# A change to a kernel

A Trainium2 kernel in raw Bass. Each change is traced through the code before it is run; then its result is given, and at the end why.

## The inputs

From the reference program:

~~~python
kernel_name = 'mk_metaformer_d1_conv_nchw512_d042e2'
~~~

The reference program's inputs, by name, type and shape:

~~~text
x: float32 [8, 512, 32, 32]
L0_conv_Wq: float32 [512, 512]
L0_conv_bq: float32 [512]
L0_conv_Wk: float32 [512, 512]
L0_conv_bk: float32 [512]
L0_conv_Wv: float32 [512, 512]
L0_conv_bv: float32 [512]
L0_conv_Wo: float32 [512, 512]
L0_conv_bo: float32 [512]
L0_ffn_gate_weight: float32 [512, 16]
L0_ffn_w1: float32 [16, 512, 512]
L0_ffn_b1: float32 [16, 512]
L0_ffn_w2: float32 [16, 512, 512]
L0_ffn_b2: float32 [16, 512]
~~~

## The kernel

This version passes the check below. Parts that the changes do not touch are left out, as marked.

~~~python
from contextlib import ExitStack
import concourse.bass as bass
from concourse import mybir
F32 = mybir.dt.float32
F32R = mybir.dt.float32r
U32 = mybir.dt.uint32
ACT = mybir.ActivationFunctionType
ALU = mybir.AluOpType
AX = mybir.AxisListType
P = 128
B, C, N = 8, 512, 1024
NT = N // P
KC = C // P
H, D = 8, 64
PAIRS = H // 2
E, FF = 16, 512
CAP = N // E * 2
EPS1, EPS2 = 1e-6, 1e-5
UP = 2 * NT
UNITS = PAIRS * UP
BLOCKS = UNITS // 2
QC = 2 * P
RING = NT + PAIRS * 4 + 2 * UNITS
def ring_norm(i):
    return i
def ring_proj(p, r):
    return NT + 4 * p + (2 * (UP * p - 2) if p else 0) + r
def ring_probs(u, c):
    return NT + 4 * min(PAIRS, (u + 2) // UP + 1) + 2 * u + c
def split_weights_dram(nc):
    wqk = nc.dram_tensor("wqk_split", [PAIRS, P, 4, KC, P], F32).ap()
    wv = nc.dram_tensor("wv_split", [P, 2, KC, C], F32).ap()
    return wqk, wv
EARLY_AT = [50, 52, 54, 55, 57, 59]
EARLY_BLOCK = [24, 25, 26, 26, 27, 28]
WRAP = [("norm", 0), ("root", 0), ("t", 4), ("norm", 1), ("n2", 0), ("t", 5), ("norm", 2), ("n2", 1),
        ("t", 6), ("norm", 3), ("n2", 2), ("t", 7), ("norm", 4), ("n2", 3), ("v", 0), ("root", 1), ("norm", 5),
        ("v", 1), ("n2", 4), ("norm", 6), ("v", 2), ("n2", 5), ("norm", 7), ("v", 3), ("n2", 6), ("v", 4),
        ("n2", 7), ("v", 5), ("v", 6), ("v", 7)]
RES_TILES = {5: [6, 7], 26: [0], 27: [1, 2], 28: [3, 4], 29: [5]}
def attention(nc, x, wT, b_row, b_col, gate, out, n2_dram, aff_dram, ident):
    wqk_dram, wv_dram = split_weights_dram(nc)
    rinv_rows = nc.dram_tensor("rinv_rows", [BLOCKS, QC], F32).ap()
    with ExitStack() as ctx:
        def sb(name, shape, dt=F32):
            return ctx.enter_context(nc.sbuf_tensor(name, shape, dt))
        def sem(name):
            return ctx.enter_context(nc.semaphore(name))
# ... lines 49 to 55 left out
        V = sb("V", [P, NT, PAIRS, 4, D], F32R)
        prob = sb("prob", [P, 2, N])
        tok = prob[:, :, :].rearrange("p a (s c) -> p (a s) c", c=C)
        PT = sb("PT", [P, 2, 2, NT, QC], F32R)
# ... lines 60 to 63 left out
        oT = sb("oT", [P, KC, N])
        spare = sb("spare", [P, 2, C])
        def res(i):
            return oT[:, i // 2, (i % 2) * C:(i % 2) * C + C] if i < 6 else spare[:, i - 6, :]
        affT = oT[0:E, KC - 1, :]
        Rs = sb("Rs", [P, 4, QC])
        oHL = sb("oHL", [P, 2, QC])
        oS2 = sb("oS2", [P, 2, QC])
        n2T = Rs[:, :, :].rearrange("p (a b) c -> p a (b c)", a=2).rearrange("p a (k t) -> p a k t", k=KC)
        bv_bc = sb("bv_bc", [P, C])
        bo_bc = sb("bo_bc", [P, C])
        bqk = sb("bqk", [P, 2, KC])
        gate_sb = sb("gate_sb", [P, KC, E])
        nmax = sb("nmax", [P, UNITS])
        rsum = sb("rsum", [P, UNITS])
        rinv = sb("rinv", [P, UNITS])
# ... lines 80 to 93 left out
        S = ctx.enter_context(nc.psum_tensor("S", [P, 2, N], F32))
        ring = ctx.enter_context(nc.psum_tensor("ring", [P, 2, 512], F32))
        O = ctx.enter_context(nc.psum_tensor("O", [P, 2, 512], F32))
# ... lines 97 to 108 left out
        x_in = [sem(f"x_in{i}") for i in range(2)]
        res_in = [sem(f"res_in{i}") for i in range(4)]
        rinv_out = sem("rinv_out")
        Rs_in = [sem(f"Rs_in{i}") for i in range(4)]
        wv_in = sem("wv_in")
        w0_in = sem("w0_in")
        wqk_in = sem("wqk_in")
# ... lines 116 to 137 left out
        rinv_done = sem("rinv_done")
        pv_done = sem("pv_done")
        o_copied = sem("o_copied")
        o_shift = sem("o_shift")
        o_sum = sem("o_sum")
        o_norm = sem("o_norm")
        os_hi = sem("os_hi")
        os_lo = sem("os_lo")
# ... lines 146 to 156 left out
        sp_passed, pool_passed = sem("sp_passed"), sem("pool_passed")
        dve_passed, pe_passed = sem("dve_passed"), sem("pe_passed")
        block = ctx.enter_context(nc.Block())
        def all_images(engine, image):
            with engine.Fori(0, B - 1) as b:
                image(b, False)
            image(B - 1, True)
        EARLY = 2 * (PAIRS - 1)
        QB = NT // 2
        PIECES = EARLY + QB
        def piece(j):
            if j < EARLY:
                return j // 2, slice(j % 2 * 512, j % 2 * 512 + 512)
            return PAIRS - 1, slice((j - EARLY) * QC, (j - EARLY) * QC + QC)
        def blocks_of_piece(j):
            if j < EARLY:
                return j // 2 * NT + QB + 2 * (j % 2) + 2
            return BLOCKS - QB + (j - EARLY) + 1
        def staged(j, h):
            if j == 0:
                return kd[:, h, :, :].rearrange("p l n -> p (l n)")
            return qs[:, :, :].rearrange("p a n -> p (a n)") if h == 0 else wqk[:, :, :, :].rearrange(
                "p w k c -> p (w k c)")
        def flat(ap):
            return ap.rearrange("p a n -> p (a n)")
        splits = [(flat(prob[:, :, :]), flat(PT[:, 0, 1, :, :]), flat(PT[:, 1, 1, :, :]), 1.0),
# ... lines 183 to 186 left out
        def _(sp):
            def load_x(j):
                for i in range(2):
                    sp.dma_start(xt[:, 4 * i:4 * i + 4, :],
                                 x[j, :, :].rearrange("(i p) c -> p i c", p=P)[:, 4 * i:4 * i + 4, :]
                                 ).then_inc(x_in[i], 16)
            def load_pair(p):
                sp.dma_start(wqk[:, :, :, :].bitcast(F32), wqk_dram[p]).then_inc(wqk_in, 16)
            def load_first_pair():
                sp.dma_start(w0.bitcast(F32), wqk_dram[0]).then_inc(w0_in, 16)
            def duplicate_k(j, p):
                for r in range(2):
                    sp.wait_ge(ring_lo, j * RING + ring_proj(p, r) + 1)
                    cols = slice(r * 512, r * 512 + 512)
                    for odd in range(2):
                        rows, other = slice(D * odd, D * odd + D), slice(D * (1 - odd), D * (1 - odd) + D)
                        sp.dma_start(kd[other, odd, :, cols].bitcast(F32),
                                     kd[rows, odd, :, cols].bitcast(F32)).then_inc(k_dup, 16)
            load_x(0)
            raw = prob[:, :, :].rearrange("p a n -> p (a n)").rearrange("p (k c) -> p k c", k=KC)
            sp.dma_start(raw, wT[2]).then_inc(wv_raw_in, 16)
            sp.dma_start(bqk[:, :, :], b_col).then_inc(consts_in, 16)
            sp.dma_start(bv_bc[:, :], b_row[2:3, :].broadcast_to([P, C])).then_inc(consts_in, 16)
            sp.dma_start(bo_bc[:, :], b_row[3:4, :].broadcast_to([P, C])).then_inc(consts_in, 16)
            sp.dma_start(gate_sb[:, :, :], gate).then_inc(consts_in, 16)
            for j in range(2):
# ... lines 213 to 217 left out
            for p in range(PAIRS):
# ... lines 219 to 223 left out
                for j in range(2):
                    for h in range(2):
                        half = staged(j, h).bitcast(F32).rearrange("p (k c) -> p k c", k=KC)
                        sp.dma_start(wqk_dram[p, :, 2 * j + h, :, :],
                                     half[:, :, p * P:(p + 1) * P]).then_inc(w_out if p else w0_out, 16)
            sp.wait_ge(w_out, 16 * 4 * (PAIRS - 1))
            load_pair(1)
            duplicate_k(0, 0)
            def image(b, last):
                if not last:
                    sp.wait_ge(ring_filled, b * RING + ring_norm(NT - 1) + 1)
                    load_x(b + 1)
                src = x[b, :, :].rearrange("(i p) c -> p i c", p=P)
                dst = oT[:, 0:3, :].rearrange("p k (h c) -> p k h c", c=C)
                def load_residual(k):
                    if k == 3:
                        sp.dma_start(spare[:, :, :], src[:, 6:8, :]).then_inc(res_in[k], 16)
                        return
                    sp.wait_ge(os_lo, b * PIECES + 2 * k + 2)
                    sp.sem_inc(sp_passed, 1)
                    sp.dma_start(dst[:, k, :, :], src[:, 2 * k:2 * k + 2, :]).then_inc(res_in[k], 16)
                def spread_inverse(m):
                    row = rinv_rows[m:m + 1, :]
                    odd = m // QB % 2
                    sp.wait_ge(rinv_done, b * BLOCKS + m + 1)
                    sp.dma_start(row.rearrange("a (u p) -> p (a u)", p=P), rinv[:, 2 * m:2 * m + 2],
                                 allow_slow_non_contiguous=True).then_inc(rinv_out, 16)
                    sp.wait_ge(rinv_out, b * (16 * BLOCKS) + 16 * m + 16)
                    sp.sem_inc(sp_passed, 1)
                    if m >= 4:
                        sp.wait_ge(o_norm, b * BLOCKS + m - 3)
                    sp.dma_start(Rs[D * odd:D * odd + D, m % 4, :], row.broadcast_to([D, QC])
                                 ).then_inc(Rs_in[m % 4], 16)
                for m in range(BLOCKS):
                    if m % NT == NT - 1 and m < BLOCKS - 1:
                        p = m // NT + 1
                        duplicate_k(b, p)
                        if p < PAIRS - 1 or not last:
                            sp.wait_ge(ring_filled, b * RING + ring_proj(p, 3) + 1)
                            load_pair(p % (PAIRS - 1) + 1)
                    spread_inverse(m)
                    if m == 2:
                        load_residual(3)
                    if m in (26, 27, 29):
                        load_residual((26, 27, 29).index(m))
                if not last:
                    sp.wait_ge(pv_done, b * BLOCKS + BLOCKS)
                    sp.dma_start(wv.bitcast(F32), wv_dram).then_inc(wv_in, 16)
                    load_first_pair()
                rows = out[b, :, :].rearrange("(i p) c -> i p c", p=P)
                n2_rows = n2_dram[b, :, :].rearrange("(i p) c -> i p c", p=P)
                for i in range(NT):
                    sp.wait_ge(t_done, b * NT + i + 1)
                    sp.dma_start(rows[i, :, :], res(i)).then_inc(t_out[i // 4], 16)
                for i in range(NT):
                    sp.wait_ge(norm_done[1], b * NT + i + 1)
                    sp.dma_start(n2_rows[i, :, :], res(i)).then_inc(n2_out, 16)
                if not last:
                    duplicate_k(b + 1, 0)
                sp.wait_ge(affT_copied, b * 2 + 2)
                sp.dma_start(aff_dram[b, :, :], affT).then_inc(aff_out, 16)
                sp.wait_ge(t_out[0], b * (16 * 4) + 16 * 4)
                sp.wait_ge(t_out[1], b * (16 * 4) + 16 * 4)
                sp.wait_ge(n2_out, b * (16 * NT) + 16 * NT)
                sp.wait_ge(aff_out, b * 16 + 16)
                sp.sem_inc(sp_passed, 1)
            all_images(sp, image)
        @block.gpsimd
        def _(pool):
            def low_of_v(j):
                for i in range(NT):
                    pool.wait_ge(v_hi, j * NT + i + 1)
                    src = tok[:, i % 4, :].rearrange("p (a h d) -> p a h d", a=PAIRS, h=2)
                    nc.gpsimd.tensor_tensor(V[:, i, :, 1:3, :], src,
                                            V[:, i, :, 0:4:3, :].bitcast(F32), ALU.subtract).then_inc(v_lo, 1)
            nc.gpsimd.memset(ones[:, :], 1.0).then_inc(ones_set, 1)
            pool.wait_ge(consts_in, 64)
            low_of_v(0)
            def image(b, last):
                def low_of_output(j, blocks):
                    chunk, cols = piece(j)
                    pool.wait_ge(o_norm, b * BLOCKS + blocks)
                    pool.wait_ge(os_hi, b * PIECES + j + 1)
                    nc.gpsimd.tensor_tensor(oS[:, 1, chunk, cols], oT[:, chunk, cols],
                                            oS[:, 0, chunk, cols].bitcast(F32), ALU.subtract).then_inc(os_lo, 1)
                def add_bo(i):
                    pool.wait_ge(res_in[i // 2], b * 16 + 16)
                    nc.gpsimd.tensor_tensor(res(i), res(i), bo_bc[:, :], ALU.add).then_inc(xbo, 1)
                def tiles_added(m):
                    return sum(len(v) for k, v in RES_TILES.items() if k <= m)
                def pieces_split(m):
                    return sum(k - 2 < m for k in EARLY_BLOCK) + max(0, m - (BLOCKS - QB))
                for m in range(BLOCKS):
                    pair, odd, q = m // NT, m // QB % 2, m % QB
                    rows, other = slice(D * odd, D * odd + D), slice(D * (1 - odd), D * (1 - odd) + D)
                    if m:
                        pool.wait_ge(o_norm, b * BLOCKS + m)
                        pool.sem_inc(pool_passed, 1)
                    for i in RES_TILES.get(m, []):
                        add_bo(i)
                    if m in RES_TILES:
                        pool.wait_ge(xbo, b * NT + tiles_added(m))
                        pool.sem_inc(pool_passed, 1)
                    if pieces_split(m):
                        pool.wait_ge(os_lo, b * PIECES + pieces_split(m))
                        pool.sem_inc(pool_passed, 1)
                    pool.wait_ge(o_copied, b * BLOCKS + m + 1)
                    pool.sem_inc(pool_passed, 1)
                    nc.gpsimd.tensor_copy(oS2[rows, m % 2, :], oHL[other, m % 2, :]).then_inc(o_shift, 1)
                    pool.wait_ge(o_shift, b * BLOCKS + m + 1)
                    nc.gpsimd.tensor_tensor(oHL[rows, m % 2, :], oHL[rows, m % 2, :], oS2[rows, m % 2, :],
                                            ALU.add).then_inc(o_sum, 1)
                    pool.wait_ge(o_sum, b * BLOCKS + m + 1)
                    pool.wait_ge(Rs_in[m % 4], b * (4 * BLOCKS) + 16 * (m // 4) + 16)
                    nc.gpsimd.tensor_tensor(oT[rows, pair, q * QC:(q + 1) * QC], oHL[rows, m % 2, :],
                                            Rs[rows, m % 4, :], ALU.mult).then_inc(o_norm, 1)
                    for j in range(EARLY):
                        if EARLY_BLOCK[j] == m + 2:
                            low_of_output(j, m + 1)
                    if m >= BLOCKS - QB:
                        low_of_output(EARLY + m - (BLOCKS - QB), m + 1)
                if not last:
                    low_of_v(b + 1)
                pool.wait_ge(n2_out, b * (16 * NT) + 16 * NT)
                pool.wait_ge(aff_out, b * 16 + 16)
                pool.sem_inc(pool_passed, 1)
            all_images(pool, image)
        @block.scalar
        def _(act):
            def root(n, count, tiles):
                act.wait_ge(ve_done[n], count + 1)
                nc.scalar.activation(std[:, n, tiles], ve[:, n, tiles], ACT.Sqrt).then_inc(std_done[n], 1)
            def high_of_norm(j, i):
                k = ring_norm(i)
                act.wait_ge(ring_filled, j * RING + k + 1)
                nc.scalar.activation(nT[:, 0, :, i * P:(i + 1) * P],
                                     ring[:, k % 2, :].rearrange("p (k t) -> p k t", k=KC),
                                     ACT.Copy).then_inc(ring_hi, 1)
            def high_of_v(j, i):
                act.wait_ge(v_sum, j * NT + i + 1)
                src = tok[:, i % 4, :].rearrange("p (a h d) -> p a h d", a=PAIRS, h=2)
                nc.scalar.activation(V[:, i, :, 0:4:3, :], src, ACT.Copy).then_inc(v_hi, 1)
            def high_of_proj(j, p, r0=0, r1=4):
                for r in range(r0, r1):
                    k = ring_proj(p, r)
                    act.wait_ge(ring_filled, j * RING + k + 1)
                    cols = slice((r % 2) * 512, (r % 2) * 512 + 512)
                    for odd in range(2):
                        rows = slice(D * odd, D * odd + D)
                        dst = kd[rows, odd, 0, cols] if r < 2 else qs[rows, odd, cols]
                        nc.scalar.activation(dst, ring[rows, k % 2, :], ACT.Identity,
                                             bias=bqk[rows, 1 - r // 2, p:p + 1]).then_inc(ring_hi if odd else even_hi, 1)
            def exponentials(j, s):
                act.wait_ge(max_done, j * UNITS + s + 1)
                nc.scalar.activation(prob[:, s % 2, :], S[:, s % 2, :], ACT.Exp, bias=nmax[:, s:s + 1],
                                     accum_out=rsum[:, s:s + 1]).then_inc(exp_done, 1)
            def high_of_probs(j, u):
                for c in range(2):
                    k = ring_probs(u, c)
                    act.wait_ge(ring_filled, j * RING + k + 1)
                    if u // 2 >= 2 and u % 2 == 0 and c == 0:
                        act.wait_ge(pv_done, j * BLOCKS + u // 2 - 1)
                    nc.scalar.activation(PT[:, 0, u // 2 % 2, 4 * c:4 * c + 4, u % 2 * P:u % 2 * P + P],
                                         ring[:, k % 2, :].rearrange("p (m q) -> p m q", m=4),
                                         ACT.Copy).then_inc(ring_hi, 1)
            def high_of_weights(w):
                raw, hi, _, scale = splits[w]
                nc.scalar.activation(hi, raw, ACT.Copy, scale=scale).then_inc(w_hi, 1)
            act.wait_ge(ones_set, 1)
            nc.scalar.activation(unused[:, :], ones[:, 0:1], ACT.Sqrt)
# ... lines 394 to 409 left out
            act.wait_ge(w0_out, 16 * 4)
            act.wait_ge(w_out, 16 * 4 * (PAIRS - 1))
            high_of_proj(0, 0)
            act.wait_ge(wv_out, 16)
# ... lines 414 to 417 left out
            def image(b, last):
                def high_of_output(j):
                    chunk, cols = piece(j)
                    act.wait_ge(o_norm, b * BLOCKS + blocks_of_piece(j))
                    nc.scalar.activation(oS[:, 0, chunk, cols], oT[:, chunk, cols], ACT.Copy).then_inc(os_hi, 1)
                def copy_output(m):
                    act.wait_ge(pv_done, b * BLOCKS + m + 1)
                    if m >= 2:
                        act.wait_ge(o_norm, b * BLOCKS + m - 1)
                    nc.scalar.activation(oHL[:, m % 2, :], O[:, m % 2, 0:QC], ACT.Copy).then_inc(o_copied, 1)
                for s in range(3, UNITS + 1):
                    act.wait_ge(ring_filled, b * RING + ring_probs(s - 3, 1) + 1)
# ... lines 430 to 457 left out
                def copy_logits(h):
                    act.wait_ge(logits, b * 2 + h + 1)
                    nc.scalar.activation(affT[:, 512 * h:512 * h + 512], O[0:E, h, :], ACT.Copy
                                         ).then_inc(logits_copied, 1)
# ... lines 462 to 484 left out
        def _(dve):
            def low_of_weights(w):
                raw, hi, lo, scale = splits[w]
                dve.wait_ge(w_hi, w + 1)
                nc.vector.scalar_tensor_tensor(out=lo, in0=raw, scalar=scale, in1=hi.bitcast(F32),
                                               op0=ALU.mult, op1=ALU.subtract).then_inc(w_lo, 1)
            def statistics(n, j, i, src):
                nc.vector.bn_stats(stats[:, n, i, :], src).then_inc(stats_done[n], 1)
            def variance(n, count, tiles, done, eps):
                dve.wait_ge(stats_done[n], done)
                dve.sem_inc(dve_passed, 1)
                for i in range(tiles.start, tiles.stop):
                    last_mv = nc.vector.bn_aggr(mv[:, n, i, :], stats[:, n, i, :])
                last_mv.then_inc(mv_done[n], 1)
                dve.wait_ge(mv_done[n], count + 1)
                nc.vector.tensor_scalar(ve[:, n, tiles], mv[:, n, tiles, 1], eps, None, ALU.add
                                        ).then_inc(ve_done[n], 1)
            def inverse_root(n, count, tiles):
                a, c, out_r, v_e = r0[:, tiles], r1[:, tiles], rstd[:, n, tiles], ve[:, n, tiles]
                dve.wait_ge(std_done[n], count + 1)
                nc.vector.reciprocal(a, std[:, n, tiles]).then_inc(newton[n], 1)
                dve.wait_ge(newton[n], count * 5 + 1)
                nc.vector.tensor_tensor(c, a, a, ALU.mult).then_inc(newton[n], 1)
                dve.wait_ge(newton[n], count * 5 + 2)
                nc.vector.tensor_tensor(out_r, c, v_e, ALU.mult).then_inc(newton[n], 1)
                dve.wait_ge(newton[n], count * 5 + 3)
                nc.vector.tensor_scalar(c, out_r, -0.5, 1.5, ALU.mult, ALU.add).then_inc(newton[n], 1)
                dve.wait_ge(newton[n], count * 5 + 4)
                nc.vector.tensor_tensor(out_r, a, c, ALU.mult).then_inc(newton[n], 1)
                dve.wait_ge(newton[n], count * 5 + 5)
            def normalise(n, i, tile):
                nc.vector.tensor_scalar(tile, tile, mv[:, n, i, 0:1], rstd[:, n, i:i + 1],
                                        ALU.subtract, ALU.mult).then_inc(norm_done[n], 1)
            def low_of_norm(j, i):
                k = ring_norm(i)
                dve.wait_ge(ring_hi, j * RING + k + 1)
                nc.vector.tensor_tensor(nT[:, 1, :, i * P:(i + 1) * P],
                                        ring[:, k % 2, :].rearrange("p (k t) -> p k t", k=KC),
                                        nT[:, 0, :, i * P:(i + 1) * P].bitcast(F32),
                                        ALU.subtract).then_inc(ring_lo, 1)
            def sum_of_v(j, i):
                dve.wait_ge(v_filled, j * NT + i + 1)
                if i >= 4:
                    dve.wait_ge(v_lo, j * NT + i - 3)
                nc.vector.tensor_tensor(tok[:, i % 4, :], O[:, i % 2, :], bv_bc[:, :], ALU.add).then_inc(v_sum, 1)
# ... lines 530 to 547 left out
            def maximum(j, s):
                dve.wait_ge(s_filled, j * UNITS + s + 1)
                nc.vector.tensor_reduce(nmax[:, s:s + 1], S[:, s % 2, :], AX.X, ALU.max, negate=True
                                        ).then_inc(max_done, 1)
# ... lines 552 to 558 left out
            for i in range(NT + 2):
# ... lines 560 to 565 left out
                if i >= 6:
                    sum_of_v(0, i - 6)
            nc.vector.tensor_scalar(bqk[:, 0, :], bqk[:, 0, :], D ** -0.5, None, ALU.mult).then_inc(bq_scaled, 1)
            dve.wait_ge(bq_scaled, 1)
            for i in range(4, NT):
# ... lines 571 to 575 left out
            def image(b, last):
                def tile_t(i):
                    dve.wait_ge(y_filled, b * NT + i + 1)
                    dve.wait_ge(xbo, b * NT + (2 if i >= 6 else i + 3))
                    nc.vector.tensor_tensor(res(i), S4[:, i % 4, :], res(i), ALU.add).then_inc(t_done, 1)
                    dve.wait_ge(t_done, b * NT + i + 1)
                    statistics(1, b, i, res(i))
                for s in range(2, UNITS + 2):
                    if s < UNITS and s % UP == 0:
                        p = s // UP
                        def next_statistics(r):
                            i = 4 * (p - 1) + r
                            if r == 0:
                                dve.wait_ge(x_in[p - 1], b * 16 + 32)
                            statistics(0, b + 1, i, xt[:, i, :])
# ... lines 591 to 603 left out
                                                ALU.subtract).then_inc(ring_lo, 1)
                        if c == 0 and s < UNITS and s % UP == 0:
                            maximum(b, s)
                    if u % 2 == 1:
                        dve.wait_ge(exp_done, b * UNITS + u + 1)
                        nc.vector.reciprocal(rinv[:, u - 1:u + 1], rsum[:, u - 1:u + 1]).then_inc(rinv_done, 1)
                if not last:
                    inverse_root(0, b + 1, slice(0, NT))
                for i in range(NT):
# ... lines 613 to 655 left out
        def _(pe):
            def products(dst, pairs):
                for n, (l, r) in enumerate(pairs):
                    last_mm = nc.tensor.matmul(dst, l, r, start=(n == 0), stop=(n == len(pairs) - 1))
                return last_mm
            HL = [(0, 0), (0, 1), (1, 0)]
            def turn_norm(j, i, first):
                k = ring_norm(i)
                pe.wait_ge(norm_done[0], j * NT + i + 1)
                if not first or i >= 2:
                    pe.wait_ge(ring_lo, j * RING + k - 1)
                for c in range(KC):
                    last_t = nc.tensor.transpose(ring[:, k % 2, c * P:(c + 1) * P], xt[:, i, c * P:(c + 1) * P], ident)
                last_t.then_inc(ring_filled, 1)
            def project_v(j, i):
                pe.wait_ge(ring_lo, j * RING + ring_norm(i) + 1)
                if i >= 2:
                    pe.wait_ge(v_sum, j * NT + i - 1)
                products(O[:, i % 2, :], [(nT[:, l, c, i * P:(i + 1) * P], wv[:, w, c, :])
                                          for c in range(KC) for l, w in HL]).then_inc(v_filled, 1)
# ... lines 676 to 688 left out
            def scores(j, s):
                odd, i = s // NT % 2, s % NT
                if s % UP == 0:
                    pe.wait_ge(ring_lo, j * RING + ring_proj(s // UP, 3) + 1)
                    pe.wait_ge(k_dup, j * (64 * PAIRS) + 64 * (s // UP) + 64)
                if s >= 2:
                    pe.wait_ge(exp_done, j * UNITS + s - 1)
                for m in range(2):
                    for l in range(2):
                        last_mm = nc.tensor.matmul(S[:, s % 2, 512 * m:512 * m + 512], qs[:, odd, i * P:(i + 1) * P],
                                                   kd[:, odd, l, 512 * m:512 * m + 512],
                                                   start=(l == 0), stop=(l == 1))
                last_mm.then_inc(s_filled, 1)
            def turn_probs(j, u, c):
                k = ring_probs(u, c)
                pe.wait_ge(exp_done, j * UNITS + u + 1)
                pe.wait_ge(ring_lo, j * RING + k - 1)
                for m in range(4):
                    last_t = nc.tensor.transpose(ring[:, k % 2, m * P:(m + 1) * P],
                                                 prob[:, u % 2, (4 * c + m) * P:(4 * c + m + 1) * P], ident)
                last_t.then_inc(ring_filled, 1)
            for i in range(NT):
                turn_norm(0, i, True)
# ... lines 712 to 724 left out
            def image(b, last):
                def product_with_v(m, part):
                    head = m // QB
                    if part == 0:
                        if m == 0:
                            pe.wait_ge(v_lo, b * NT + NT)
                        if m >= 2:
                            pe.wait_ge(o_copied, b * BLOCKS + m - 1)
                        pe.wait_ge(ring_lo, b * RING + ring_probs(2 * m + 1, 1) + 1)
                    for t in range(2 * part, 2 * part + 2):
                        for l in range(2):
                            last_mm = nc.tensor.matmul(
                                O[:, m % 2, 0:QC],
                                V[:, t, head // 2, 2 * (head % 2):2 * (head % 2) + 2, :].rearrange("p h d -> p (h d)"),
                                PT[:, l, m % 2, t, :],
                                start=(t + l == 0), stop=(t == NT - 1 and l == 1))
                    if part == 3:
                        last_mm.then_inc(pv_done, 1)
                def turn_and_multiply(u, m, half):
                    for c in range(2):
                        if m >= 0:
                            product_with_v(m, 2 * half + c)
                        turn_probs(b, u, c)
                def project_out(i, part):
                    if part == 0:
                        pe.wait_ge(os_lo, b * PIECES + EARLY)
                        if i < 4:
                            pe.wait_ge(exp_done, b * UNITS + UNITS - 1 + i // 2)
                        else:
                            pe.wait_ge(t_done, b * NT + i - 3)
                    else:
                        pe.wait_ge(os_lo, b * PIECES + EARLY + i // 2 + 1)
                    for c in range(KC - 1) if part == 0 else [KC - 1]:
                        for n, (l, w) in enumerate(HL):
                            last_mm = nc.tensor.matmul(S4[:, i % 4, :], oS[:, l, c, i * P:(i + 1) * P], wo[:, w, c, :],
                                                       start=(c + n == 0), stop=(c == KC - 1 and n == 2))
                    if part == 1:
                        last_mm.then_inc(y_filled, 1)
                for s in range(3, UNITS):
                    m, half = (s - 5) // 2, (s - 5) % 2
                    if s % UP == 0:
# ... lines 766 to 768 left out
                        turn_probs(b, s - 2, 0)
                        product_with_v(m, 2)
                        product_with_v(m, 3)
                        turn_probs(b, s - 2, 1)
                        scores(b, s)
                    else:
                        scores(b, s)
# ... lines 776 to 779 left out
                project_out(1, 0)
                product_with_v(BLOCKS - 2, 2)
                product_with_v(BLOCKS - 2, 3)
                project_out(2, 0)
                for part in range(4):
                    product_with_v(BLOCKS - 1, part)
                project_out(0, 1)
                project_out(1, 1)
                project_out(3, 0)
                project_out(2, 1)
# ... lines 790 to 801 left out
                def turn_n2(i):
                    pe.wait_ge(norm_done[1], b * NT + i + 1)
                    if i >= 2:
                        pe.wait_ge(n2_copied, b * NT + i - 1)
                    for c in range(KC):
                        last_t = nc.tensor.transpose(S4[:, 2 + i % 2, c * P:(c + 1) * P],
                                                     res(i)[:, c * P:(c + 1) * P], ident)
                    last_t.then_inc(n2_filled, 1)
                if not last:
                    project_pair(b + 1, 0, 0, 3)
# ... lines 812 to 842 left out
                for h in range(2):
                    for i in range(4):
                        last_t = nc.tensor.transpose(O[0:E, 1 - h, i * P:(i + 1) * P], aff[:, 4 * h + i, :], ident)
                    last_t.then_inc(affT_filled, 1)
            all_images(pe, image)
def program(nc, out, x, wT, b_row, b_col, gate, w1, w2, b1, b2):
    n2 = nc.dram_tensor("n2_rows", [B, N, C], F32).ap()
    aff = nc.dram_tensor("affinities", [B, E, N], F32).ap()
    with ExitStack() as ctx:
        ident = ctx.enter_context(nc.sbuf_tensor("ident", [P, P], F32))
        idx = ctx.enter_context(nc.sbuf_tensor("idx", [P, E * B], U32))
        gates = ctx.enter_context(nc.sbuf_tensor("gates", [P, E * B], F32))
        ident_made = ctx.enter_context(nc.semaphore("ident_made"))
        with nc.Block() as block:
            @block.gpsimd
            def _(pool):
                nc.gpsimd.memset(ident[:, :], 0.0).then_inc(ident_made, 1)
                pool.wait_ge(ident_made, 1)
                nc.gpsimd.affine_select(out=ident[:, :], in_=ident[:, :], compare_op=ALU.not_equal, fill=1.0,
                                        base=0, pattern=[[-1, P]], channel_multiplier=1).then_inc(ident_made, 1)
                pool.wait_ge(ident_made, 2)
# ... lines 864 to 866 left out
def experts(nc, aff_dram, w1, w2, b1, b2, out_rows, n2_rows, ident, idx, gates):
    STEPS = CAP // 8
    G = 4
    COLS = G * CAP
    with ExitStack() as ctx:
        def sb(name, shape, dt=F32):
            return ctx.enter_context(nc.sbuf_tensor(name, shape, dt))
        def sem(name):
            return ctx.enter_context(nc.semaphore(name))
        wraw = sb("wraw", [P, 2 * KC, FF])
        ws = sb("ws", [P, 2, 2, 2 * KC, FF], F32R)
        b1s = sb("b1s", [P, 2, KC])
        b2s = sb("b2s", [P, 2, C])
        idxc = sb("idxc", [P, 2, B], U32)
        gatec = sb("gatec", [P, 2, B])
        xg = sb("xg", [P, 2, G, C])
        xT = sb("xT", [P, 2, 2, KC, COLS], F32R)
        hf = sb("hf", [P, 2, COLS])
# ... lines 885 to 890 left out
        posf = sb("posf", [P, CAP])
        base_i = sb("base_i", [P, B, E], mybir.dt.int32)
        base_f = sb("base_f", [P, B, E])
        xr = ctx.enter_context(nc.psum_tensor("xr", [P, 2, 512], F32))
        p1 = ctx.enter_context(nc.psum_tensor("p1", [P, 2, 512], F32))
        p2 = ctx.enter_context(nc.psum_tensor("p2", [P, 4, 512], F32))
        aff_in = sem("aff_in")
# ... lines 898 to 921 left out
        WCH = 2 * KC
        def every_expert(engine, expert):
            expert(0, 0, False)
            expert(1, 1, False)
            with engine.Fori(1, E // 2 - 1) as twos:
                expert(2 * twos, 0, False)
                expert(2 * twos + 1, 1, False)
            expert(E - 2, 0, False)
            expert(E - 1, 1, True)
        def started(e, g, n):
            return type(e) is not int or e > 0 or g > 0 or n >= 0
        @block.sync
        def _(sp):
            def load(e, k):
                sp.dma_start(wraw[:, 0:KC, :], w1[e]).then_inc(w_in, 16)
                sp.dma_start(wraw[:, KC:2 * KC, :], w2[e]).then_inc(w_in, 16)
                sp.dma_start(b1s[:, k, :], b1[e]).then_inc(b12_in[k], 16)
                sp.dma_start(b2s[:, k, :], b2[e].broadcast_to([P, C])).then_inc(b12_in[k], 16)
# ... lines 940 to 952 left out
            def columns(e, k):
                nc.gpsimd.tensor_copy(idxc[:, k, :], idx[:, bass.ds(e * B, B)])
                nc.gpsimd.tensor_copy(gatec[:, k, :], gates[:, bass.ds(e * B, B)]).then_inc(cols_made, 1)
            def gather(k, g):
                for j in range(G):
                    pool.indirect_dma_start(
                        out=xg[:, g, j, :], out_offset=None, in_=n2_rows,
                        in_offset=bass.IndirectOffsetOnAxis(ap=idxc[:, k, G * g + j:G * g + j + 1], axis=0),
                    ).then_inc(gathered[g], 16)
            def scatter(e, k, g):
                for j in range(G):
                    pool.wait_ge(y_done, e * (2 * G) + G * g + j + 1)
                    if type(e) is not int or e > 0:
                        pool.wait_ge(added[G * g + j], e * 16)
                    pool.sem_inc(pool_passed2, 1)
                    pool.indirect_dma_start(
                        out=out_rows, out_offset=bass.IndirectOffsetOnAxis(ap=idxc[:, k, G * g + j:G * g + j + 1], axis=0),
                        in_=y[:, g, j, :], in_offset=None, compute_op=ALU.add,
                    ).then_inc(added[G * g + j], 16)
# ... lines 972 to 1001 left out
            def turn(v, g, j):
                act.wait_ge(xr_filled, v * G + j + 1)
                nc.scalar.activation(xT[:, g, 0, :, j * P:(j + 1) * P],
                                     xr[:, j % 2, :].rearrange("p (k t) -> p k t", k=KC),
                                     ACT.Copy).then_inc(xr_hi, 1)
# ... lines 1007 to 1037 left out
            def split_chunk(e, k, c):
                if c == 0:
                    dve.wait_ge(w_in, e * 32 + 32)
                nc.vector.tensor_copy(ws[:, k, 0, c, :], wraw[:, c, :]).then_inc(ws_hi, 1)
                dve.wait_ge(ws_hi, e * WCH + c + 1)
                nc.vector.tensor_tensor(ws[:, k, 1, c, :], wraw[:, c, :], ws[:, k, 0, c, :].bitcast(F32),
                                        ALU.subtract).then_inc(ws_lo, 1)
            def turn(v, g, j):
                dve.wait_ge(xr_hi, v * G + j + 1)
                nc.vector.tensor_tensor(xT[:, g, 1, :, j * P:(j + 1) * P],
                                        xr[:, j % 2, :].rearrange("p (k t) -> p k t", k=KC),
                                        xT[:, g, 0, :, j * P:(j + 1) * P].bitcast(F32),
                                        ALU.subtract).then_inc(xr_lo, 1)
# ... lines 1051 to 1106 left out
        def _(pe):
            HL = [(0, 0), (0, 1), (1, 0)]
            def products(dst, pairs):
                for n, (l, r) in enumerate(pairs):
                    last = nc.tensor.matmul(dst, l, r, start=(n == 0), stop=(n == len(pairs) - 1))
                return last
            def turn(e, v, g, j):
                if j == 0:
                    pe.wait_ge(gathered[g], e * (16 * G) + 16 * G)
                if type(v) is not int or v > 0 or j >= 2:
                    pe.wait_ge(xr_lo, v * G + j - 1)
                for c in range(KC):
                    last = nc.tensor.transpose(xr[:, j % 2, c * P:(c + 1) * P], xg[:, g, j, c * P:(c + 1) * P],
                                               ident)
                last.then_inc(xr_filled, 1)
# ... lines 1122 to 1154 left out
_OUT = "out_dram"
def kernel(**inputs):
# ... lines 1157 to 1161 left out
    def chunks(w):
        return w.reshape(*w.shape[:-2], KC, P, w.shape[-1]).swapaxes(-3, -2)
# ... lines 1164 to 1176 left out
    d = {k: nc.dram_tensor(k, v.shape, F32, kind="ExternalInput").ap() for k, v in arrays.items()}
    out = nc.dram_tensor(_OUT, (B, N, C), F32, kind="ExternalOutput").ap()
# ... lines 1179 to 1182 left out
~~~

## The check

Each version is built for the chip and then run in the instruction-level simulator with its race detector on. The run must end, and the outputs must be finite and agree with the reference within bounds. A version can fail by a data race, a semaphore race, a deadlock, NaN or inf, wrong values, a read of memory that it has not written, or a refusal by the build. The simulator fills memory that was never written with NaN and refuses most reads of bytes that still belong to an earlier tile.

## Change 1, to the kernel above

~~~diff
--- before.py
+++ after.py
@@ -37,10 +37,13 @@
         ("t", 6), ("norm", 3), ("n2", 2), ("t", 7), ("norm", 4), ("n2", 3), ("v", 0), ("root", 1), ("norm", 5),
         ("v", 1), ("n2", 4), ("norm", 6), ("v", 2), ("n2", 5), ("norm", 7), ("v", 3), ("n2", 6), ("v", 4),
         ("n2", 7), ("v", 5), ("v", 6), ("v", 7)]
-RES_TILES = {5: [6, 7], 26: [0], 27: [1, 2], 28: [3, 4], 29: [5]}
+RES_TILES = {5: [6, 7], 26: [0, 1], 27: [2], 28: [3, 4], 29: [5]}
+HEAD_UNITS = NT
+HEAD_BLOCKS = NT // 2
+NORMS = H - 1 + HEAD_BLOCKS
 def attention(nc, x, wT, b_row, b_col, gate, out, n2_dram, aff_dram, ident):
     wqk_dram, wv_dram = split_weights_dram(nc)
-    rinv_rows = nc.dram_tensor("rinv_rows", [BLOCKS, QC], F32).ap()
+    rinv_rows = nc.dram_tensor("rinv_rows", [H - 1, N], F32).ap()
     with ExitStack() as ctx:
         def sb(name, shape, dt=F32):
             return ctx.enter_context(nc.sbuf_tensor(name, shape, dt))
@@ -66,10 +69,10 @@
         def res(i):
             return oT[:, i // 2, (i % 2) * C:(i % 2) * C + C] if i < 6 else spare[:, i - 6, :]
         affT = oT[0:E, KC - 1, :]
-        Rs = sb("Rs", [P, 4, QC])
+        Rs = sb("Rs", [P, N])
         oHL = sb("oHL", [P, 2, QC])
         oS2 = sb("oS2", [P, 2, QC])
-        n2T = Rs[:, :, :].rearrange("p (a b) c -> p a (b c)", a=2).rearrange("p a (k t) -> p a k t", k=KC)
+        n2T = Rs[:, :].rearrange("p (a k t) -> p a k t", a=2, k=KC)
         bv_bc = sb("bv_bc", [P, C])
         bo_bc = sb("bo_bc", [P, C])
         bqk = sb("bqk", [P, 2, KC])
@@ -109,7 +112,7 @@
         x_in = [sem(f"x_in{i}") for i in range(2)]
         res_in = [sem(f"res_in{i}") for i in range(4)]
         rinv_out = sem("rinv_out")
-        Rs_in = [sem(f"Rs_in{i}") for i in range(4)]
+        Rs_in = [sem(f"Rs_in{i}") for i in range(2)]
         wv_in = sem("wv_in")
         w0_in = sem("w0_in")
         wqk_in = sem("wqk_in")
@@ -158,9 +161,8 @@
         dve_passed, pe_passed = sem("dve_passed"), sem("pe_passed")
         block = ctx.enter_context(nc.Block())
         def all_images(engine, image):
-            with engine.Fori(0, B - 1) as b:
-                image(b, False)
-            image(B - 1, True)
+            for b in range(B):
+                image(b, b == B - 1)
         EARLY = 2 * (PAIRS - 1)
         QB = NT // 2
         PIECES = EARLY + QB
@@ -168,10 +170,8 @@
             if j < EARLY:
                 return j // 2, slice(j % 2 * 512, j % 2 * 512 + 512)
             return PAIRS - 1, slice((j - EARLY) * QC, (j - EARLY) * QC + QC)
-        def blocks_of_piece(j):
-            if j < EARLY:
-                return j // 2 * NT + QB + 2 * (j % 2) + 2
-            return BLOCKS - QB + (j - EARLY) + 1
+        def norms_of_piece(j):
+            return 2 * (j // 2) + 2 if j < EARLY else H - 1 + (j - EARLY) + 1
         def staged(j, h):
             if j == 0:
                 return kd[:, h, :, :].rearrange("p l n -> p (l n)")
@@ -240,32 +240,29 @@
                         sp.dma_start(spare[:, :, :], src[:, 6:8, :]).then_inc(res_in[k], 16)
                         return
                     sp.wait_ge(os_lo, b * PIECES + 2 * k + 2)
-                    sp.sem_inc(sp_passed, 1)
                     sp.dma_start(dst[:, k, :, :], src[:, 2 * k:2 * k + 2, :]).then_inc(res_in[k], 16)
-                def spread_inverse(m):
-                    row = rinv_rows[m:m + 1, :]
-                    odd = m // QB % 2
-                    sp.wait_ge(rinv_done, b * BLOCKS + m + 1)
-                    sp.dma_start(row.rearrange("a (u p) -> p (a u)", p=P), rinv[:, 2 * m:2 * m + 2],
-                                 allow_slow_non_contiguous=True).then_inc(rinv_out, 16)
-                    sp.wait_ge(rinv_out, b * (16 * BLOCKS) + 16 * m + 16)
-                    sp.sem_inc(sp_passed, 1)
-                    if m >= 4:
-                        sp.wait_ge(o_norm, b * BLOCKS + m - 3)
-                    sp.dma_start(Rs[D * odd:D * odd + D, m % 4, :], row.broadcast_to([D, QC])
-                                 ).then_inc(Rs_in[m % 4], 16)
-                for m in range(BLOCKS):
-                    if m % NT == NT - 1 and m < BLOCKS - 1:
-                        p = m // NT + 1
+                def spread_inverse(h):
+                    row, units = rinv_rows[h:h + 1, :], slice(HEAD_UNITS * h, HEAD_UNITS * h + HEAD_UNITS)
+                    odd = h % 2
+                    sp.wait_ge(rinv_done, b * NORMS + h + 1)
+                    sp.dma_start(row.rearrange("a (p u) -> p (a u)", p=P), rinv[:, units]).then_inc(rinv_out, 16)
+                    sp.wait_ge(rinv_out, b * (16 * (H - 1)) + 16 * h + 16)
+                    if h >= 2:
+                        sp.wait_ge(o_norm, b * NORMS + h - 1)
+                    sp.dma_start(Rs[D * odd:D * odd + D, :], row.broadcast_to([D, N])).then_inc(Rs_in[odd], 16)
+                load_residual(3)
+                for h in range(H - 1):
+                    if h % 2 == 1:
+                        p = h // 2 + 1
                         duplicate_k(b, p)
                         if p < PAIRS - 1 or not last:
                             sp.wait_ge(ring_filled, b * RING + ring_proj(p, 3) + 1)
                             load_pair(p % (PAIRS - 1) + 1)
-                    spread_inverse(m)
-                    if m == 2:
-                        load_residual(3)
-                    if m in (26, 27, 29):
-                        load_residual((26, 27, 29).index(m))
+                    if h == H - 2:
+                        load_residual(0)
+                        load_residual(1)
+                    spread_inverse(h)
+                load_residual(2)
                 if not last:
                     sp.wait_ge(pv_done, b * BLOCKS + BLOCKS)
                     sp.dma_start(wv.bitcast(F32), wv_dram).then_inc(wv_in, 16)
@@ -300,9 +297,9 @@
             pool.wait_ge(consts_in, 64)
             low_of_v(0)
             def image(b, last):
-                def low_of_output(j, blocks):
+                def low_of_output(j):
                     chunk, cols = piece(j)
-                    pool.wait_ge(o_norm, b * BLOCKS + blocks)
+                    pool.wait_ge(o_norm, b * NORMS + norms_of_piece(j))
                     pool.wait_ge(os_hi, b * PIECES + j + 1)
                     nc.gpsimd.tensor_tensor(oS[:, 1, chunk, cols], oT[:, chunk, cols],
                                             oS[:, 0, chunk, cols].bitcast(F32), ALU.subtract).then_inc(os_lo, 1)
@@ -313,35 +310,44 @@
                     return sum(len(v) for k, v in RES_TILES.items() if k <= m)
                 def pieces_split(m):
                     return sum(k - 2 < m for k in EARLY_BLOCK) + max(0, m - (BLOCKS - QB))
+                def norms_made(m):
+                    return m // HEAD_BLOCKS if m <= BLOCKS - HEAD_BLOCKS else H - 1 + m - (BLOCKS - HEAD_BLOCKS)
                 for m in range(BLOCKS):
-                    pair, odd, q = m // NT, m // QB % 2, m % QB
+                    head, q = m // HEAD_BLOCKS, m % HEAD_BLOCKS
+                    pair, odd = head // 2, head % 2
                     rows, other = slice(D * odd, D * odd + D), slice(D * (1 - odd), D * (1 - odd) + D)
+                    cols = slice(q * QC, (q + 1) * QC)
                     if m:
-                        pool.wait_ge(o_norm, b * BLOCKS + m)
-                        pool.sem_inc(pool_passed, 1)
+                        pool.wait_ge(o_sum, b * BLOCKS + m)
+                        pool.wait_ge(o_norm, b * NORMS + norms_made(m))
                     for i in RES_TILES.get(m, []):
                         add_bo(i)
                     if m in RES_TILES:
                         pool.wait_ge(xbo, b * NT + tiles_added(m))
-                        pool.sem_inc(pool_passed, 1)
                     if pieces_split(m):
                         pool.wait_ge(os_lo, b * PIECES + pieces_split(m))
-                        pool.sem_inc(pool_passed, 1)
                     pool.wait_ge(o_copied, b * BLOCKS + m + 1)
-                    pool.sem_inc(pool_passed, 1)
                     nc.gpsimd.tensor_copy(oS2[rows, m % 2, :], oHL[other, m % 2, :]).then_inc(o_shift, 1)
                     pool.wait_ge(o_shift, b * BLOCKS + m + 1)
-                    nc.gpsimd.tensor_tensor(oHL[rows, m % 2, :], oHL[rows, m % 2, :], oS2[rows, m % 2, :],
+                    nc.gpsimd.tensor_tensor(oT[rows, pair, cols], oHL[rows, m % 2, :], oS2[rows, m % 2, :],
                                             ALU.add).then_inc(o_sum, 1)
-                    pool.wait_ge(o_sum, b * BLOCKS + m + 1)
-                    pool.wait_ge(Rs_in[m % 4], b * (4 * BLOCKS) + 16 * (m // 4) + 16)
-                    nc.gpsimd.tensor_tensor(oT[rows, pair, q * QC:(q + 1) * QC], oHL[rows, m % 2, :],
-                                            Rs[rows, m % 4, :], ALU.mult).then_inc(o_norm, 1)
+                    if head == H - 1:
+                        pool.wait_ge(o_sum, b * BLOCKS + m + 1)
+                        nc.gpsimd.tensor_tensor(oT[rows, pair, cols], oT[rows, pair, cols], Rs[rows, cols],
+                                                ALU.mult).then_inc(o_norm, 1)
+                    elif q == HEAD_BLOCKS - 1:
+                        pool.wait_ge(o_sum, b * BLOCKS + m + 1)
+                        pool.wait_ge(Rs_in[odd], b * (16 * (PAIRS - odd)) + 16 * pair + 16)
+                        whole = oT[rows, pair, :].rearrange("d (u p) -> d u p", p=P)
+                        nc.gpsimd.tensor_tensor(whole, whole, Rs[rows, :].rearrange("d (p u) -> d u p", p=P),
+                                                ALU.mult).then_inc(o_norm, 1)
                     for j in range(EARLY):
                         if EARLY_BLOCK[j] == m + 2:
-                            low_of_output(j, m + 1)
+                            pool.wait_ge(o_sum, b * BLOCKS + m + 1)
+                            pool.wait_ge(o_norm, b * NORMS + norms_made(m + 1))
+                            low_of_output(j)
                     if m >= BLOCKS - QB:
-                        low_of_output(EARLY + m - (BLOCKS - QB), m + 1)
+                        low_of_output(EARLY + m - (BLOCKS - QB))
                 if not last:
                     low_of_v(b + 1)
                 pool.wait_ge(n2_out, b * (16 * NT) + 16 * NT)
@@ -418,12 +424,15 @@
             def image(b, last):
                 def high_of_output(j):
                     chunk, cols = piece(j)
-                    act.wait_ge(o_norm, b * BLOCKS + blocks_of_piece(j))
+                    act.wait_ge(o_norm, b * NORMS + norms_of_piece(j))
                     nc.scalar.activation(oS[:, 0, chunk, cols], oT[:, chunk, cols], ACT.Copy).then_inc(os_hi, 1)
                 def copy_output(m):
                     act.wait_ge(pv_done, b * BLOCKS + m + 1)
+                    if m >= BLOCKS - HEAD_BLOCKS:
+                        cols = slice(m % HEAD_BLOCKS * QC, m % HEAD_BLOCKS * QC + QC)
+                        nc.scalar.activation(Rs[D:2 * D, cols], O[D:2 * D, m % 2, QC:2 * QC], ACT.Copy)
                     if m >= 2:
-                        act.wait_ge(o_norm, b * BLOCKS + m - 1)
+                        act.wait_ge(o_sum, b * BLOCKS + m - 1)
                     nc.scalar.activation(oHL[:, m % 2, :], O[:, m % 2, 0:QC], ACT.Copy).then_inc(o_copied, 1)
                 for s in range(3, UNITS + 1):
                     act.wait_ge(ring_filled, b * RING + ring_probs(s - 3, 1) + 1)
@@ -604,9 +613,11 @@
                                                 ALU.subtract).then_inc(ring_lo, 1)
                         if c == 0 and s < UNITS and s % UP == 0:
                             maximum(b, s)
-                    if u % 2 == 1:
+                    group = HEAD_UNITS if u < UNITS - HEAD_UNITS else 2
+                    if u % group == group - 1:
+                        units = slice(u + 1 - group, u + 1)
                         dve.wait_ge(exp_done, b * UNITS + u + 1)
-                        nc.vector.reciprocal(rinv[:, u - 1:u + 1], rsum[:, u - 1:u + 1]).then_inc(rinv_done, 1)
+                        nc.vector.reciprocal(rinv[:, units], rsum[:, units]).then_inc(rinv_done, 1)
                 if not last:
                     inverse_root(0, b + 1, slice(0, NT))
                 for i in range(NT):
@@ -738,13 +749,23 @@
                                 V[:, t, head // 2, 2 * (head % 2):2 * (head % 2) + 2, :].rearrange("p h d -> p (h d)"),
                                 PT[:, l, m % 2, t, :],
                                 start=(t + l == 0), stop=(t == NT - 1 and l == 1))
-                    if part == 3:
+                    if part == 3 and m < BLOCKS - HEAD_BLOCKS:
                         last_mm.then_inc(pv_done, 1)
+                def inverse_sums(m):
+                    if m < BLOCKS - HEAD_BLOCKS:
+                        return
+                    pe.wait_ge(rinv_done, b * NORMS + H - 1 + m - (BLOCKS - HEAD_BLOCKS) + 1)
+                    for j in range(2):
+                        last_t = nc.tensor.transpose(O[:, m % 2, QC + j * P:QC + (j + 1) * P],
+                                                     rinv[:, 2 * m + j:2 * m + j + 1].broadcast_to([P, P]), ident)
+                    last_t.then_inc(pv_done, 1)
                 def turn_and_multiply(u, m, half):
                     for c in range(2):
                         if m >= 0:
                             product_with_v(m, 2 * half + c)
                         turn_probs(b, u, c)
+                    if m >= 0 and half == 1:
+                        inverse_sums(m)
                 def project_out(i, part):
                     if part == 0:
                         pe.wait_ge(os_lo, b * PIECES + EARLY)
@@ -769,6 +790,7 @@
                         turn_probs(b, s - 2, 0)
                         product_with_v(m, 2)
                         product_with_v(m, 3)
+                        inverse_sums(m)
                         turn_probs(b, s - 2, 1)
                         scores(b, s)
                     else:
@@ -780,9 +802,11 @@
                 project_out(1, 0)
                 product_with_v(BLOCKS - 2, 2)
                 product_with_v(BLOCKS - 2, 3)
+                inverse_sums(BLOCKS - 2)
                 project_out(2, 0)
                 for part in range(4):
                     product_with_v(BLOCKS - 1, part)
+                inverse_sums(BLOCKS - 1)
                 project_out(0, 1)
                 project_out(1, 1)
                 project_out(3, 0)
@@ -875,10 +899,6 @@
             return ctx.enter_context(nc.semaphore(name))
         wraw = sb("wraw", [P, 2 * KC, FF])
         ws = sb("ws", [P, 2, 2, 2 * KC, FF], F32R)
-        b1s = sb("b1s", [P, 2, KC])
-        b2s = sb("b2s", [P, 2, C])
-        idxc = sb("idxc", [P, 2, B], U32)
-        gatec = sb("gatec", [P, 2, B])
         xg = sb("xg", [P, 2, G, C])
         xT = sb("xT", [P, 2, 2, KC, COLS], F32R)
         hf = sb("hf", [P, 2, COLS])
@@ -891,6 +911,10 @@
         posf = sb("posf", [P, CAP])
         base_i = sb("base_i", [P, B, E], mybir.dt.int32)
         base_f = sb("base_f", [P, B, E])
+        b2s = sb("b2s", [P, 2, C])
+        b1s = sb("b1s", [P, 2, KC])
+        idxc = sb("idxc", [P, 2, B], U32)
+        gatec = sb("gatec", [P, 2, B])
         xr = ctx.enter_context(nc.psum_tensor("xr", [P, 2, 512], F32))
         p1 = ctx.enter_context(nc.psum_tensor("p1", [P, 2, 512], F32))
         p2 = ctx.enter_context(nc.psum_tensor("p2", [P, 4, 512], F32))
~~~

### Trace

1. The hunks, in order.
- `RES_TILES`: tile 1 moves from block 27 to 26. New `HEAD_UNITS` = 8, `HEAD_BLOCKS` = 4, `NORMS` = 11.
- `rinv_rows` becomes [7, 1024]; `Rs` [P, 1024], with `n2T` the same bytes; `Rs_in` has 2 semaphores.
- `all_images`: `Fori` becomes a Python loop over 8 images.
- `norms_of_piece` replaces `blocks_of_piece`.
- SP: `spread_inverse(h)` per head 0..6; `load_residual(3)` moves to the image top; loads 0 and 1 precede `spread_inverse(6)`; `sp_passed` increments go.
- Pool: the sum writes `oT`; one multiply per head, per block for head 7; new waits on `o_sum`, `o_norm`; `pool_passed` increments go.
- ACT: `high_of_output` uses `norms_of_piece`; `copy_output` copies `O[64:128, m%2, 256:512]` to `Rs` for m ≥ 28 and waits on `o_sum`.
- DVE: reciprocals in groups of 8 units, then 2.
- PE: `inverse_sums(m)` transposes `rinv` into `O` and carries `pv_done` for m ≥ 28.
- `experts`: four allocations change order only.

2. Counts per image. `rinv_done`: u = 7, 15, ..., 55 give 7, and u = 57, 59, 61, 63 give 4, total 11 = `NORMS`. `o_norm`: blocks 3, 7, ..., 27 give 7, blocks 28..31 give 4, total 11. `Rs_in[0]` gets heads 0, 2, 4, 6 (64), `Rs_in[1]` heads 1, 3, 5 (48), matching `16 * (PAIRS - odd)`. `pv_done` stays 32: 28 from matmuls, 4 from transposes. The calls for m = 28, 29 sit in lines left out of `image`.

3. Layout of the inverses. `row.rearrange("a (p u) -> p (a u)", p=P)` puts `rinv[p, 8h+u]` at index 8p+u. Pool reads `Rs[rows, :].rearrange("d (p u) -> d u p")` against `oT` viewed as `d u p`, token 128u+p. The two agree. For head 7, the transpose of column 2m+j broadcast to [P, P] puts `rinv[c, 2m+j]` in column c of every partition, at 256+128j. That equals token 256q+128j+c.

4. Does the transpose spoil the sum in bank `O[:, m%2]`? The Trainium skill, "PSUM — Partial Sum Buffer", states that a first matmul clears written-bits, not data. The transposes follow part 3, the group's last matmul, and the next group in that bank opens with a `start` of its own (`start=(t + l == 0)` for blocks 30 and 31). ACT reads after `act.wait_ge(pv_done, b * BLOCKS + m + 1)`, which now fires on the last transpose. PE refills the bank after `pe.wait_ge(o_copied, b * BLOCKS + m - 1)`; that increment sits on the second ACT copy, behind the `Rs` copy in ACT's FIFO. The step-0 operand `broadcast_to([P, P])` keeps dim 0 as partitions; on a step-0 PE read the Trainium skill does not say, so this stays open.

5. Early pieces, deadlock? Pool calls `low_of_output(j)` at m = 22, 23, 24, 24, 25, 26 for j = 0..5, needing `o_norm` 2, 2, 4, 4, 6, 6. `norms_made(m + 1)` is 5, 6, 6, 6, 6, 6, which covers each need. SP at h = 6: `load_residual(0)` needs `os_lo` ≥ 2 (block 23), `load_residual(1)` ≥ 4 (block 24). Pool block 26 waits `res_in[0]`. `spread_inverse(6)` is needed at block 27, and `load_residual(2)` needs `os_lo` ≥ 6 (block 26), used at blocks 28 and 29. Pool reaches block 24 on heads ≤ 5 only, which SP has spread already, so no cycle shows. `tiles_added(26)` = 4 and `tiles_added(27)` = 5 keep the order 6, 7, 0, 1, 2 that `tile_t` counts.

6. SP's write to `Rs` against the earlier head. For h ≥ 2, `sp.wait_ge(o_norm, b * NORMS + h - 1)` means head h−2's multiply is complete: h = 2 waits 1, h = 6 waits 5 (head 4). For h = 0, 1 the earlier users are last image's `n2T` and head 7. SP ends that image with `sp.wait_ge(aff_out, b * 16 + 16)`, which follows the logits.

7. ACT's write to `Rs[64:128, cols]` at m = 28. The previous reader of these bytes is Pool's head 5 multiply at block 23, reading `Rs[64:128, :]` whole, which increments `o_norm` to 6. The previous writer is SP's DMA for h = 5. The copy stands before `act.wait_ge(o_sum, ...)`. What has ACT waited for? `copy_output(27)` waited `o_sum` ≥ 26, the sum of block 25. Pool issued that sum after `pool.wait_ge(o_norm, b * NORMS + norms_made(m))` with `norms_made(24)` = 6. So the head 5 multiply, and the DMA it waited on through `Rs_in[1]`, are complete before block 24 starts. The chain holds. Blocks 29..31 write other columns. Pool's read follows `pool.wait_ge(o_copied, ...)`, posted by the next ACT instruction in FIFO order, not by the `Rs` copy itself.

8. `oHL` reuse. `copy_output(m)` waits `o_sum` ≥ m−1, the sum of block m−2, now the last reader of slot m%2. The shift before it is covered by `pool.wait_ge(o_shift, ...)`. `oS2[rows, m%2]` is rewritten after `pool.wait_ge(o_sum, b * BLOCKS + m)`. Both slots are protected.

9. `load_residual(3)` at the image top writes `spare`. Its last users in image b−1 are the SP stores, PE `turn_n2` and DVE's normalise. SP waited `t_out`, `n2_out` and `aff_out` in full. `aff_out` follows `affT_copied`, after PE's final transposes, which come after `turn_n2` in PE program order. This closes.

10. Pool's earlier write of `oT`. Block 0 now writes `oT[0:64, 0, 0:256]` at the sum. Pool ended the last image waiting on `n2_out` and `aff_out`. In the printed lines the `t_out` stores are waited by SP only. Previously Pool's write followed `Rs_in`, hence SP's image-end waits on `t_out`. Now the first `oT` write has no wait on `Rs_in`. Is the store `sp.dma_start(rows[i], res(i)).then_inc(t_out[i // 4], 16)` ordered another way? `normalise(1, i, res(i))` overwrites `res(i)` in place, so in the passing code it must follow that store, and `n2_out` follows `norm_done[1]`. The DVE lines with that wait are left out; the in-place rewrite makes the chain `t_out` → normalise → `n2_out` → Pool the likely one.

11. Unrolled images and semaphore races. All waits are now constants, the largest near 7·152+152 = 1216 and `k_dup` near 2048+256, values the loop reached as well. `rinv_out` has one DMA in flight, waited before the next. `Rs_in[odd]` for head h+2 is issued only after `o_norm` shows that Pool passed the wait for head h. `res_in[k]` gets one DMA per image. The removed `sp_passed` and `pool_passed` increments had no printed waiter; a waiter in the left-out lines cannot be seen.

12. `rinv` writes. DVE rewrites `rinv[:, 56:64]` next image, long after PE's transposes: those precede the next `scores` on PE, and the reciprocal waits `exp_done`. `inverse_sums(28)` needs unit 57's reciprocal, whose exponentials precede that block's product, so PE does not block DVE.

13. Weighing. No printed line gives a certain fault. Open points: the step-0 transpose operand (build), the unseen `t_out` chain, and removed marker increments. The riskiest new access is ACT's write to `Rs[D:2 * D, cols]`, closed by `act.wait_ge(o_sum, b * BLOCKS + m - 1)` at m = 27 with Pool's `o_norm` wait at block 24. The forecast is a pass.

Verdict before the run: it passes the check (chance of passing: 62 in 100).

### Result

The version passed the check. It also gave the right result on a Trainium2 chip.

## Why change 1 passed

A near version failed with a data race:

~~~text
RaceCondition: Serialization hazard (Pool instruction with Q7 core 0 reading SBUF partitions 64-79 then Pool instruction with Q7 core 4 reading SBUF partitions 64-79): the earlier instruction is Pool instruction #70 and engine Pool is only synchronized with Pool instructions through #69 when the current instruction issues; two Q7 cores both reading, or both writing, the same 16 SBUF partitions at the same time can corrupt data and hang the Pool engine (seen on trn2 hardware). Make the Pool engine wait for the earlier instruction's completion before it issues the current one.
Earlier instruction:
[cut]
~~~

From that version to this one:

~~~diff
--- before.py
+++ after.py
@@ -344,4 +344,6 @@
                     for j in range(EARLY):
                         if EARLY_BLOCK[j] == m + 2:
+                            pool.wait_ge(o_sum, b * BLOCKS + m + 1)
+                            pool.wait_ge(o_norm, b * NORMS + norms_made(m + 1))
                             low_of_output(j)
                     if m >= BLOCKS - QB:
~~~

The weakest place is Pool's call of `low_of_output(j)` at blocks 22 and 23, both of head 5, where `rows` is 64:128. Q7 cores count from the operand's start partition, so in that block's sum or multiply core 0 reads partitions 64-79. The subtraction in `low_of_output` spans all 128 partitions, so there core 4 reads 64-79.

The rule comes from the message: two cores must not read the same 16 partitions at once, so Pool must wait for the earlier instruction to complete. The Trainium skill, "GPSIMD Engine Reference", states that consecutive Pool instructions are no barrier between cores.

The original kernel was protected by `low_of_output(j, m + 1)`, which waited on the current block's multiply. After the change `norms_of_piece(j)` is only 2 for j = 0 and 1, long since met. Two added lines close the gap. `pool.wait_ge(o_sum, b * BLOCKS + m + 1)` covers block 22's sum. `pool.wait_ge(o_norm, b * NORMS + norms_made(m + 1))`, 6 at block 23, covers head 5's multiply.

The near version lacks both lines. Instruction #70 is likely block 22's sum, with #69 the shift covered by `o_shift`. Removing only one of the two lines: not run.

The trace in hindsight. The trace reached the outcome without examining the deciding hazard. Step 5 evaluated the added `o_norm` wait (5, 6, 6, 6, 6, 6, correct) for deadlock only. No step compared Q7 cores across neighbouring Pool instructions, and step 13 ranked ACT's `Rs` write riskiest. Steps 5 to 8 carried the forecast.

Step 11 is false in "`k_dup` near 2048+256": the largest wait is 7·256 + 192 + 64 = 2048. Its "All waits are now constants" holds for `attention` only, since `experts` keeps its `Fori`. Step 1 overstates that the `sp_passed` and `pool_passed` increments go: the one at the end of each image stays on both engines.

Steps 2, 6, 9, 10 and 11 rested partly on left-out lines, and step 10's `t_out` chain was a guess. The result settles step 4's doubt: the broadcast transpose operand built and gave right values on the chip. The check raised no `t_out` race, and the removed increments caused no hang.

To carry over. When a change loosens the wait in front of a Pool instruction, compare its operands' start partitions with those of every earlier Pool instruction whose completion Pool has not waited for, the one just before it first.
